# A change to a kernel

A Trainium2 kernel in raw Bass. Each change is traced through the code before it is run; then its result is given, and at the end why.

## The inputs

From the reference program:

~~~python
kernel_name = 'mk_adj_preln_d1_adj_r2_d87f23'
_drawn_inputs = setup_inputs
def setup_inputs(seed: int=0):
    np.random.seed(seed)
    _w = jnp.asarray
    def _rec_inputs():
        import jax
        import jax.numpy as jnp
        _gk = jax.random.key(seed)
        x = -0.0002928 + 1 * jax.random.normal(jax.random.fold_in(_gk, 1), (4096, 512), jnp.float32)
        _a = jax.random.bernoulli(jax.random.fold_in(_gk, 2), 0.000976562, (4096, 4096))
        _a = jnp.logical_or(_a, jnp.swapaxes(_a, -1, -2))
        _a = jnp.logical_or(_a, jnp.eye(4096, dtype=bool))
        _af = _a.astype(jnp.float32)
        adj = _af
        return (x, adj)
    x, adj = _rec_inputs()
    def _L0_gnn_setup():
        import jax, jax.numpy as jnp
        import numpy as np
        import math
        SENT_DIM = 512
        N_SENT = 2048
        key = jax.random.key(seed)
        ks = jax.random.split(key, 8)
        D = SENT_DIM
        s = 1.0 / math.sqrt(D)
        return {'sent_embed': jax.random.normal(ks[0], (N_SENT, D), dtype=jnp.float32), 'adj_tensor': jax.random.randint(ks[1], (N_SENT, N_SENT), 0, 2).astype(jnp.float32), 'W_q': jax.random.uniform(ks[2], (D, D), jnp.float32, -s, s), 'b_q': jax.random.uniform(ks[3], (D,), jnp.float32, -s, s), 'W_k': jax.random.uniform(ks[4], (D, D), jnp.float32, -s, s), 'b_k': jax.random.uniform(ks[5], (D,), jnp.float32, -s, s), 'W_v': jax.random.uniform(ks[6], (D, D), jnp.float32, -s, s), 'b_v': jax.random.uniform(ks[7], (D,), jnp.float32, -s, s)}
    _L0_gnn_all = _L0_gnn_setup()
    _L0_gnn_in = {k: v for k, v in _L0_gnn_all.items() if k in ('W_q', 'b_q', 'W_k', 'b_k', 'W_v', 'b_v')}
    del _L0_gnn_all
    return {'x': x, 'adj': adj, 'L0_gnn_W_q': _L0_gnn_in['W_q'], 'L0_gnn_b_q': _L0_gnn_in['b_q'], 'L0_gnn_W_k': _L0_gnn_in['W_k'], 'L0_gnn_b_k': _L0_gnn_in['b_k'], 'L0_gnn_W_v': _L0_gnn_in['W_v'], 'L0_gnn_b_v': _L0_gnn_in['b_v']}
def setup_inputs(seed=0):
    import zlib
    import numpy as np
    out = dict(_drawn_inputs(seed))
    spreads = {}
    factors = {'L0_gnn_W_q': 5.579,
     'L0_gnn_b_q': 8.0,
     'L0_gnn_W_k': 5.623,
     'L0_gnn_b_k': 8.0,
     'L0_gnn_b_v': 3.31}
    for name, (base, spread) in spreads.items():
        noise = np.random.default_rng([zlib.crc32(name.encode()), seed]).standard_normal(out[name].shape)
        drawn = base * np.exp(spread * noise) if base else spread * noise
        out[name] = jnp.asarray(drawn.astype(out[name].dtype))
    for name, factor in factors.items():
        out[name] = (out[name] * factor).astype(out[name].dtype)
    return out
~~~

## The kernel

This version passes the check below. Parts that the changes do not touch are left out, as marked.

~~~python
from contextlib import ExitStack
import concourse.bass as bass
from concourse import mybir
F32 = mybir.dt.float32
F16 = mybir.dt.float16
I32 = mybir.dt.int32
ALU = mybir.AluOpType
ACT = mybir.ActivationFunctionType
AX_X = mybir.AxisListType.X
ABSMAX = bass.bass_isa.ReduceOp.absmax
P = 128
NODES = 4096
DIM = 512
KC = DIM // P
TILES = NODES // P
CHUNK = 512
CHUNKS = NODES // CHUNK
BLOCKS = CHUNK // P
QUARTERS = 4
GROUP = 4
GROUPS = TILES // GROUP
EPS = 1e-5
SCALE = 1.0 / DIM ** 0.5
MASKED = -10000.0
# ... lines 25 to 29 left out
def adj_preln_attention(nc, x, adj, wq, bq, wk, bk, wv, bv, out):
    ctx = ExitStack()
    with ctx:
        def sb(name, shape, dt):
            return ctx.enter_context(nc.sbuf_tensor(name, shape, dt))
# ... lines 35 to 40 left out
        rows = sb("rows", [P, TILES, DIM], F32)
        v_pair = rows[:, :, :].bitcast(F16)
        ring = [sb(f"ring{u}", [P, NODES], F32) for u in range(2)]
        m_hi = sb("m_hi", [P, KC, DIM], F16)
        m_lo = sb("m_lo", [P, KC, DIM], F16)
# ... lines 46 to 51 left out
        t_rows = sb("t_rows", [P, DIM], F32)
        u_all = sb("u_all", [P, DIM], F32)
        x_again = [sb(f"x_again{u}", [P, DIM], F32) for u in range(2)]
        o_rows = [sb(f"o_rows{u}", [P, DIM], F32) for u in range(2)]
        ident = sb("ident", [P, P], F32)
        s_all = sb("s_all", [P, TILES], F32)
        s_tile = [sb(f"s_tile{u}", [P, 1], F32) for u in range(2)]
# ... lines 59 to 69 stand in the diff
        gain = sb("gain", [P, 1], F32)
        neg_gain = sb("neg_gain", [P, 1], F32)
        gain_inv = sb("gain_inv", [P, 1], F32)
        masked_at = sb("masked_at", [P, 1], F32)
        out_gain = sb("out_gain", [P, 1], F32)
# ... lines 75 to 118 stand in the diff
        stored = [sem("stored_a"), sem("stored_b")]
        class At:
            def __init__(self, half, u):
                self.half, self.u, self.n = half, u, half * 2 + u
            def back(self, k=1):
                d = self.u - k
# ... lines 125 to 130 stand in the diff
                eng.wait_ge(s, value)
        def wide(ap3, n):
            if known(n):
# ... lines 134 to 139 left out
        def tile_of(ap3, n, a, b):
            if known(n):
                return ap3[:, n, a:b]
            return ap3[:, bass.ds(n, 1), a:b].rearrange("p o d -> p (o d)")
        block = ctx.enter_context(nc.Block())
        @block.sync
        def _(sp):
            sp.dma_start(wv_sb, wv.rearrange("(k p) n -> p k n", p=P)).then_inc(S["wv_loaded"], 16)
            sp.dma_start(bv_all[:, :], bv.rearrange("(o n) -> o n", o=1).partition_broadcast(P)
                         .rearrange("p o n -> p (o n)")).then_inc(S["bv_loaded"], 16)
            for j, b in enumerate((bq, bk)):
                sp.dma_start(b_cols[:, j, :], b.rearrange("(k p) -> p k", p=P),
                             allow_slow_non_contiguous=True).then_inc(S["bias_loaded"], 16)
            sp.dma_start(wq_sb, wq.rearrange("(k p) n -> p k n", p=P)).then_inc(S["wqk_loaded"], 16)
# ... lines 154 to 174 stand in the diff
                row, row_back, row_next = start(at.n - 2), start(at.n - 1), start(at.n + 1)
                for q in range(QUARTERS):
                    if has_next:
                        if prev:
                            after(sp, "p_ready", CHUNKS * at.back().n + 2 * q + 2)
# ... lines 180 to 192 stand in the diff
            step(At(1, 1))
            with sp.Fori(2, TILES // 2 - 1) as i:
                step(At(i, 0))
                step(At(i, 1))
            last = TILES // 2 - 1
# ... lines 198 to 201 left out
            for u in range(2):
                sp.wait_ge(stored[u], 16 * (TILES // 2))
        @block.gpsimd
        def _(pool):
            nc.gpsimd.memset(ident[:, :], 0.0).then_inc(S["ident_zero"], 1)
            nc.gpsimd.memset(zeros[:, :], 0.0).then_inc(S["zeros_ready"], 1)
            pool.wait_ge(S["ident_zero"], 1)
            nc.gpsimd.affine_select(out=ident[:, :], in_=ident[:, :], compare_op=ALU.not_equal, fill=1.0,
                                    base=0, pattern=[[-1, P]], channel_multiplier=1
                                    ).then_inc(S["ident_ready"], 1)
            for k in range(2):
# ... lines 213 to 234 stand in the diff
            pe.wait_ge(S["wv_loaded"], 16)
            for k in range(KC):
                for e in range(KC):
# ... lines 238 to 284 stand in the diff
                                       start=(k == 0 and j == 0), stop=(k == KC - 1 and j == 2))
                mm.then_inc(S["t_ready"], 1)
            def transpose_t(at):
                after(pe, "t_copied", at.n + 1)
                after(pe, "tT_lo_ready", at.n)
                for k in range(KC):
                    mm = pe.transpose(tT_bank[:, k, :], t_rows[:, k * P:(k + 1) * P], ident[:, :])
                mm.then_inc(S["tT_ready"], 1)
            def scores(at, c):
# ... lines 294 to 297 left out
                for k in range(KC):
                    for j, (a, b) in enumerate(((tT_hi, hT_hi), (tT_hi, hT_lo), (tT_lo, hT_hi))):
                        mm = pe.matmul(z_bank[c % 2][:, :], a[at.u][:, k, :], b[:, k, span],
                                       start=(k == 0 and j == 0), stop=(k == KC - 1 and j == 2))
                mm.then_inc(S["z_ready"], 1)
            def transpose_p(at, c):
                after(pe, "p_ready", CHUNKS * at.n + c + 1)
                after(pe, "pT_lo_ready", CHUNKS * at.n + c - 1)
                for b in range(BLOCKS):
                    mm = pe.transpose(pT_bank[c % 2][:, b, :], probs[c % 2][:, b * P:(b + 1) * P], ident[:, :])
# ... lines 308 to 314 stand in the diff
                    for s, (a, off) in enumerate(((pT_hi, 0), (pT_hi, DIM), (pT_lo, 0))):
                        mm = pe.matmul(o_bank[at.u][:, :], a[c % 2][:, b, :], v_pair[:, j, off:off + DIM],
                                       start=(c == 0 and b == 0 and s == 0),
                                       stop=(c == CHUNKS - 1 and b == BLOCKS - 1 and s == 2))
                mm.then_inc(S["pv_done"], 1)
            def step(at, own=True, prev=True, older=True, fold=True):
                for c in range(CHUNKS):
                    if own:
                        scores(at, c)
                    if prev:
                        transpose_p(at.back(), c)
                    if c == 0 and older:
                        weigh_v(at.back(2), CHUNKS - 1)
                    if c > 0 and prev:
                        weigh_v(at.back(), c - 1)
                    if c == 2 and fold:
# ... lines 331 to 342 stand in the diff
            with pe.Fori(1, TILES // 2 - 1) as i:
                step(At(i, 0))
                step(At(i, 1))
            last = TILES // 2 - 1
            step(At(last, 0))
            step(At(last, 1), fold=False)
            step(At(last + 1, 0), own=False, fold=False)
            weigh_v(At(last, 1), CHUNKS - 1)
        @block.scalar
# ... lines 352 to 388 stand in the diff
            def exp(at, c):
                if c == 0:
                    after(act, "max_ready", at.n + 1)
                after(act, "pT_ready", CHUNKS * at.n + c - 1)
                nc.scalar.activation(probs[c % 2][:, :], ring[at.u][:, c * CHUNK:(c + 1) * CHUNK], ACT.Exp,
                                     bias=neg_max[at.u][:, 0:1], scale=gain[:, 0:1],
                                     accum_out=sums[at.u][:, c:c + 1]).then_inc(S["p_ready"], 1)
            def high_p(at, c):
                after(act, "pT_ready", CHUNKS * at.n + c + 1)
# ... lines 398 to 433 stand in the diff
            seq = [0]
            def link(ins):
                seq[0] += 1
                ins.then_inc(S["scale_seq"], 1)
                dve.wait_ge(S["scale_seq"], seq[0])
            def flat(ap3):
                return ap3.rearrange("p k n -> p (k n)")
            def magnitude(k):
                after(dve, "mag_reduced", k + 1)
                link(v.tensor_reduce(top[k][:, :], mag_all[k][:, :], AX_X, ALU.max))
                link(v.tensor_scalar(top[k][:, :], top[k][:, :], TINY, None, ALU.max))
                link(v.tensor_scalar(up_inv[k][:, :].bitcast(I32), top[k][:, :].bitcast(I32), EXPONENT, None,
                                     ALU.bitwise_and))
# ... lines 447 to 452 stand in the diff
                for k in range(KC):
# ... lines 454 to 572 stand in the diff
                after(dve, "tT_hi_ready", at.n + 1)
                v.tensor_tensor(tT_lo[at.u][:, :, :], tT_bank[:, :, :], tT_hi[at.u][:, :, :], ALU.subtract
                                ).then_inc(S["tT_lo_ready"], 1)
            def mask(at, c):
# ... lines 577 to 583 left out
                v.scalar_tensor_tensor(out=part, in0=z_bank[c % 2][:, :], scalar=s_tile[at.u][:, 0:1], in1=part,
                                       op0=ALU.add, op1=ALU.mult).then_inc(S["scored"], 1)
# ... lines 586 to 596 left out
            def finish_max(at):
                after(dve, "masked", CHUNKS * at.n + CHUNKS)
                v.tensor_scalar(neg_max[at.u][:, :], run_max[at.u][:, CHUNKS - 1:CHUNKS], neg_gain[:, 0:1], None,
                                ALU.mult).then_inc(S["max_ready"], 1)
# ... lines 601 to 605 left out
            def row_gain(at):
                after(dve, "p_ready", CHUNKS * at.n + CHUNKS)
                v.tensor_reduce(row_sum[:, :], sums[at.u][:, :], AX_X, ALU.add).then_inc(S["sum_ready"], 1)
                after(dve, "sum_ready", at.n + 1)
                v.reciprocal(row_inv[:, :], row_sum[:, :]).then_inc(S["inv_ready"], 1)
# ... lines 611 to 641 stand in the diff
    import concourse.bacc as _bacc
    from concourse import mybir as _mybir
# ... lines 644 to 654 left out
~~~

## The check

Each version is built for the chip and then run in the instruction-level simulator with its race detector on. The run must end, and the outputs must be finite and agree with the reference within bounds. A version can fail by a data race, a semaphore race, a deadlock, NaN or inf, wrong values, a read of memory that it has not written, or a refusal by the build. The simulator fills memory that was never written with NaN and refuses most reads of bytes that still belong to an earlier tile. The race detector takes semaphore waits and drains, with what follows from them, as order. Queue order serves between TensorE's matmuls and transposes, except in the row-tile case below; on another engine it does not order a compute instruction's write after an earlier compute instruction's read, whatever the distance. It also counts as data races, when nothing orders them, two engines on one PSUM bank and 32-partition quadrant, reads included; two matmuls from different row tiles of one tiling mode into one bank and quadrant; and two Pool instructions in which different Q7 cores both read or both write the same 16 partitions, the cores being counted from each operand's start partition. A wait on an engine's compute instruction covers its earlier compute instructions. Most reads of SBUF or PSUM bytes last written under another tensor's name are refused, padding included.

## Change 1, to the kernel above

~~~diff
--- before.py
+++ after.py
@@ -59,11 +59,14 @@
         run_max = [sb(f"run_max{u}", [P, CHUNKS], F32) for u in range(2)]
         neg_max = [sb(f"neg_max{u}", [P, 1], F32) for u in range(2)]
         sums = [sb(f"sums{u}", [P, CHUNKS], F32) for u in range(2)]
+        bv_all = sb("bv_all", [P, DIM], F32)
         row_sum = sb("row_sum", [P, 1], F32)
         row_inv = sb("row_inv", [P, 1], F32)
         row_out = [sb(f"row_out{u}", [P, 1], F32) for u in range(2)]
-        mag = [sb(f"mag{k}", [P, 4], F32) for k in range(2)]
-        mag_all = [sb(f"mag_all{k}", [P, 4], F32) for k in range(2)]
+        mag_v = sb("mag_v", [P, KC], F32)
+        mag_m = sb("mag_m", [P, KC + 1], F32)
+        mag = [mag_v, mag_m]
+        mag_all = [sb("mag_all_v", [P, KC], F32), sb("mag_all_m", [P, KC + 1], F32)]
         top = [sb(f"top{k}", [P, 1], F32) for k in range(2)]
         up = [sb(f"up{k}", [P, 1], F32) for k in range(2)]
         up_inv = [sb(f"up_inv{k}", [P, 1], F32) for k in range(2)]
@@ -75,44 +78,47 @@
         bq_bk = sb("bq_bk", [P, 1], F32)
         b_cols = sb("b_cols", [P, 2, KC], F32)
         zeros = sb("zeros", [P, P], F32)
-        stats = sb("stats", [P, GROUP, 6], F32)
+        stats = sb("stats", [P, 6], F32)
         mean_var = sb("mean_var", [P, GROUP, 2], F32)
-        var_eps = sb("var_eps", [P, GROUP], F32)
-        std = sb("std", [P, GROUP], F32)
-        rstd = sb("rstd", [P, GROUP], F32)
+        mean = sb("mean", [P, TILES], F32)
+        var_eps = sb("var_eps", [P, TILES], F32)
+        root = sb("root", [P, TILES], F32)
+        rstd = sb("rstd", [P, TILES], F32)
         newton = sb("newton", [P, GROUP], F32)
-        wq_sb = ring[1][:, 0:KC * DIM].rearrange("p (k n) -> p k n", k=KC)
-        wk_sb = ring[1][:, KC * DIM:2 * KC * DIM].rearrange("p (k n) -> p k n", k=KC)
-        m_f32 = ring[0][:, 0:KC * DIM].rearrange("p (k n) -> p k n", k=KC)
-        wv_sb = ring[0][:, KC * DIM:2 * KC * DIM].rearrange("p (k n) -> p k n", k=KC)
-        wvT_hi = sb("wvT_hi", [P, KC, DIM], F16)
+        half = KC * DIM
+        wv_sb = ring[0][:, 0:half].rearrange("p (k n) -> p k n", k=KC)
+        wk_sb = ring[0][:, half:2 * half].rearrange("p (k n) -> p k n", k=KC)
+        wq_sb = ring[1][:, 0:half].rearrange("p (k n) -> p k n", k=KC)
+        wvT = ring[1][:, half:2 * half].bitcast(F16).rearrange("p (s k n) -> p s k n", s=2, k=KC)
+        wvT_hi, wvT_lo = wvT[:, 0], wvT[:, 1]
+        m_f32 = rows[:, TILES - GROUP:TILES, :]
         w_all = penalty[0]
         dot_waste = penalty[1]
-        bv_all = t_rows
-        b_wide = x_again[0][:, :].rearrange("p (k n) -> p k n", k=KC)
-        bk_wide = x_again[1][:, :].rearrange("p (k n) -> p k n", k=KC)
+        b_wide, bk_wide = (x_again[u][:, :].rearrange("p (k n) -> p k n", k=KC) for u in range(2))
+        normal = x_again
         v_f32 = o_rows
-        wvT_lo = sb("wvT_lo", [P, KC, DIM], F16)
         z_bank = [pb(f"z{u}", [P, CHUNK]) for u in range(2)]
         pT_bank = [pb(f"pT{u}", [P, BLOCKS, P]) for u in range(2)]
         o_bank = [pb(f"o{u}", [P, DIM]) for u in range(2)]
         t_bank = pb("t", [P, DIM])
         tT_bank = pb("tT", [P, KC, P])
-        m_bank = [z_bank[0], z_bank[1], o_bank[0], o_bank[1]]
-        wvT_bank = [pT_bank[0], pT_bank[1], t_bank[:, :].rearrange("p (k n) -> p k n", k=KC), tT_bank]
+        wvT_bank = [pT_bank[0][:, :, :], pT_bank[1][:, :, :],
+                    t_bank[:, :].rearrange("p (k n) -> p k n", k=KC), tT_bank[:, :, :]]
+        m_bank = [b.rearrange("p k n -> p (k n)") for b in wvT_bank]
         hT_bank = pT_bank
         v_bank = z_bank
         names = """wv_loaded wqk_loaded bias_loaded bv_loaded x_loaded x_back_a x_back_b
-            ident_zero ident_ready zeros_ready credits
+            ident_zero ident_ready zeros_ready
             wvT_ready wide_ready m_ready bias_products_ready
             m_copied u_copied w_copied bqbk_copied mag_ready mag_reduced scale_seq scales_ready
-            wvT_scaled_hi wvT_scaled_lo m_scaled_hi m_scaled_lo bv_scaled u_scaled
-            stats_seq var_ready std_ready normed hT_ready hT_hi_ready hT_lo_ready dots_done
-            v_ready v_summed v_hi_ready v_lo_ready s_all_ready
+            wvT_scaled_hi wvT_scaled_lo m_scaled_hi m_scaled_lo u_scaled
+            stats_ready aggregated var_ready root_ready inv_root newton_seq rstd_ready
+            normed hT_ready hT_hi_ready hT_lo_ready dots_done
+            v_ready v_copied v_lo_ready s_all_ready
             t_ready t_copied tT_ready tT_hi_ready tT_lo_ready s_tile_ready
             z_ready scored penalised masked max_ready
             p_ready pT_ready pT_hi_ready pT_lo_ready o_ready pv_done
-            sum_ready inv_ready row_out_ready relu_done added""".split()
+            sum_ready inv_ready row_out_ready o_scaled finished""".split()
         S = {n: sem(n) for n in names}
         adj_loaded = [[sem(f"adj_loaded{u}{q}") for q in range(QUARTERS)] for u in range(2)]
         x_back = [S["x_back_a"], S["x_back_b"]]
@@ -125,6 +131,8 @@
                 return At(self.half + d // 2, d % 2)
         def known(v):
             return isinstance(v, int)
+        def tile_in(g, j):
+            return At(g * (GROUP // 2) + j // 2, j % 2)
         def after(eng, name, value):
             s = S[name] if isinstance(name, str) else name
             if not known(value) or value > 0:
@@ -154,21 +162,21 @@
             sp.dma_start(wk_sb, wk.rearrange("(k p) n -> p k n", p=P)).then_inc(S["wqk_loaded"], 16)
             x_groups = x.rearrange("(g t p) d -> g p t d", t=GROUP, p=P)
             sp.dma_start(rows[:, 0:GROUP, :], x_groups[0]).then_inc(S["x_loaded"], 16)
-            with sp.Fori(1, GROUPS) as g:
+            with sp.Fori(1, GROUPS - 1) as g:
                 first = sp.snap(g * GROUP)
                 sp.wait_ge(S["x_loaded"], 16 * g)
                 sp.dma_start(rows[:, bass.ds(first, GROUP), :],
                              x_groups[bass.ds(g, 1)].rearrange("o p t d -> (o p) t d")
                              ).then_inc(S["x_loaded"], 16)
+            sp.wait_ge(S["x_loaded"], 16 * (GROUPS - 1))
+            after(sp, "m_scaled_lo", KC)
+            sp.dma_start(rows[:, TILES - GROUP:TILES, :], x_groups[GROUPS - 1]).then_inc(S["x_loaded"], 16)
             def start(n):
                 return n * P if known(n) else sp.snap(n * P)
             def load_adj(at, row, q):
                 w = NODES // QUARTERS
                 sp.dma_start(ring[at.u][:, q * w:(q + 1) * w],
                              adj[bass.ds(row, P), q * w:(q + 1) * w]).then_inc(adj_loaded[at.u][q], 16)
-            after(sp, "m_scaled_lo", 1)
-            after(sp, "m_scaled_hi", 1)
-            after(sp, "wvT_ready", KC)
             for q in range(QUARTERS):
                 load_adj(At(0, 0), 0, q)
             def step(at, has_next=True, stores=True, prev=True, reload=True):
@@ -180,13 +188,14 @@
                         load_adj(at.back(-1), row_next, q)
                     if q == 1 and stores:
                         done = at.back(2)
-                        after(sp, "added", done.n + 1)
+                        after(sp, "finished", done.n + 1)
                         sp.dma_start(out[bass.ds(row, P), :], o_rows[done.u][:, :]).then_inc(stored[done.u], 16)
                     if q == 2 and reload:
                         m = at.back()
-                        after(sp, "added", m.n - 1)
+                        after(sp, "finished", m.n - 1)
                         sp.dma_start(x_again[m.u][:, :], x[bass.ds(row_back, P), :]).then_inc(x_back[m.u], 16)
-            after(sp, "bias_products_ready", 1)
+            after(sp, "v_ready", TILES)
+            after(sp, "dots_done", TILES)
             step(At(0, 0), prev=False, stores=False, reload=False)
             step(At(0, 1), stores=False)
             step(At(1, 0))
@@ -213,22 +222,14 @@
                 after(pool, "mag_ready", k + 1)
                 nc.gpsimd.partition_all_reduce(mag_all[k][:, :], mag[k][:, :], P, ABSMAX
                                                ).then_inc(S["mag_reduced"], 1)
-            def v_low(at):
-                after(pool, "v_hi_ready", at.n + 1)
+            def low_v(at):
+                after(pool, "v_copied", at.n + 1)
                 nc.gpsimd.tensor_tensor(tile_of(v_pair, at.n, DIM, 2 * DIM), v_f32[at.u][:, :],
                                         tile_of(v_pair, at.n, 0, DIM), ALU.subtract
                                         ).then_inc(S["v_lo_ready"], 1)
             with pool.Fori(0, TILES // 2) as i:
-                v_low(At(i, 0))
-                v_low(At(i, 1))
-            def add_x(at):
-                after(pool, "relu_done", at.n + 1)
-                after(pool, x_back[at.u], 16 * at.half + 16)
-                nc.gpsimd.tensor_tensor(o_rows[at.u][:, :], o_rows[at.u][:, :], x_again[at.u][:, :],
-                                        ALU.add).then_inc(S["added"], 1)
-            with pool.Fori(0, TILES // 2) as i:
-                add_x(At(i, 0))
-                add_x(At(i, 1))
+                low_v(At(i, 0))
+                low_v(At(i, 1))
         @block.tensor
         def _(pe):
             pe.wait_ge(S["ident_ready"], 1)
@@ -238,47 +239,39 @@
                     mm = pe.transpose(wvT_bank[k][:, e, :], wv_sb[:, e, k * P:(k + 1) * P], ident[:, :])
                 mm.then_inc(S["wvT_ready"], 1)
             pe.wait_ge(S["wqk_loaded"], 32)
+            pe.wait_ge(S["wide_ready"], 2 * KC)
+            for dst, lhs, rhs in ((o_bank[0], b_wide, wk_sb), (o_bank[1], bk_wide, wq_sb)):
+                for e in range(KC):
+                    pe.matmul(dst[:, :], lhs[:, e, :], rhs[:, e, :], start=(e == 0), stop=(e == KC - 1))
+            for e in range(KC):
+                mm = pe.matmul(z_bank[0][:, 0:1], bk_wide[:, e, :], b_cols[:, 0, e:e + 1],
+                               start=(e == 0), stop=(e == KC - 1))
+            mm.then_inc(S["bias_products_ready"], 1)
             for d in range(KC):
+                after(pe, "wvT_scaled_lo", d + 1)
                 for e in range(KC):
-                    mm = pe.matmul(m_bank[d][:, :], wq_sb[:, e, d * P:(d + 1) * P], wk_sb[:, e, :],
+                    mm = pe.matmul(m_bank[d], wq_sb[:, e, d * P:(d + 1) * P], wk_sb[:, e, :],
                                    start=(e == 0), stop=(e == KC - 1))
                 mm.then_inc(S["m_ready"], 1)
-            pe.wait_ge(S["wide_ready"], 8)
-            after(pe, "wvT_scaled_lo", KC)
-            after(pe, "wvT_scaled_hi", KC)
-            for dst, lhs, rhs in ((wvT_bank[2], b_wide, wk_sb), (wvT_bank[3], bk_wide, wq_sb)):
-                for e in range(KC):
-                    pe.matmul(dst.rearrange("p k n -> p (k n)") if dst is wvT_bank[2] else
-                              dst[:, :, :].rearrange("p k n -> p (k n)"), lhs[:, e, :], rhs[:, e, :],
-                              start=(e == 0), stop=(e == KC - 1))
-            for e in range(KC):
-                mm = pe.matmul(pT_bank[0][:, 0, 0:1], bk_wide[:, e, :], b_cols[:, 0, e:e + 1],
-                               start=(e == 0), stop=(e == KC - 1))
-            mm.then_inc(S["bias_products_ready"], 1)
             def transpose_h(at):
                 after(pe, "normed", at.n + 1)
+                if known(at.n):
+                    after(pe, "m_copied", min(at.n + 1, 2))
                 after(pe, "hT_lo_ready", at.n - 1)
                 for k in range(KC):
-                    mm = pe.transpose(hT_bank[at.u][:, k, :], tile_of(rows, at.n, k * P, (k + 1) * P),
+                    mm = pe.transpose(hT_bank[at.u][:, k, :], normal[at.u][:, k * P:(k + 1) * P],
                                       ident[:, :])
                 mm.then_inc(S["hT_ready"], 1)
             def project_v(at):
                 after(pe, "hT_lo_ready", at.n + 1)
-                after(pe, "v_summed", at.n - 1)
+                after(pe, "v_copied", at.n - 1)
                 for k in range(KC):
                     for j, (a, b) in enumerate(((hT_hi, wvT_hi), (hT_hi, wvT_lo), (hT_lo, wvT_hi))):
                         mm = pe.matmul(v_bank[at.u][:, :], cols(a, k, at.n), b[:, k, :],
                                        start=(k == 0 and j == 0), stop=(k == KC - 1 and j == 2))
                 mm.then_inc(S["v_ready"], 1)
-            after(pe, "bqbk_copied", 1)
-            after(pe, "m_copied", KC)
-            for n in range(TILES):
-                transpose_h(At(n // 2, n % 2))
-                if n:
-                    project_v(At((n - 1) // 2, (n - 1) % 2))
-            project_v(At(TILES // 2 - 1, 1))
             def fold_t(at):
-                after(pe, "tT_hi_ready", at.n)
+                after(pe, "t_copied", at.n)
                 for k in range(KC):
                     for j, (a, b) in enumerate(((hT_hi, m_hi), (hT_hi, m_lo), (hT_lo, m_hi))):
                         mm = pe.matmul(t_bank[:, :], cols(a, k, at.n), b[:, k, :],
@@ -308,7 +301,7 @@
                 mm.then_inc(S["pT_ready"], 1)
             def weigh_v(at, c):
                 if c == 0:
-                    after(pe, "relu_done", at.n - 1)
+                    after(pe, "o_scaled", at.n - 1)
                 after(pe, "pT_lo_ready", CHUNKS * at.n + c + 1)
                 for b in range(BLOCKS):
                     j = c * BLOCKS + b
@@ -331,12 +324,23 @@
                         fold_t(at.back(-1))
                     if c == 3 and fold:
                         transpose_t(at.back(-1))
-            after(pe, "w_copied", 1)
-            after(pe, "u_copied", 1)
-            after(pe, "m_scaled_lo", 1)
-            after(pe, "m_scaled_hi", 1)
-            fold_t(At(0, 0))
-            transpose_t(At(0, 0))
+            def group(g, fold=False):
+                for j in range(GROUP):
+                    at = tile_in(g, j)
+                    transpose_h(at)
+                    if not (known(at.n) and at.n == 0):
+                        project_v(at.back())
+                    if fold and j == 0:
+                        fold_t(At(0, 0))
+                    if fold and j == 1:
+                        transpose_t(At(0, 0))
+            after(pe, "bqbk_copied", 1)
+            group(0)
+            with pe.Fori(1, GROUPS - 1) as g:
+                group(g)
+            after(pe, "m_scaled_lo", KC)
+            group(GROUPS - 1, fold=True)
+            project_v(tile_in(GROUPS - 1, GROUP - 1))
             after(pe, "v_lo_ready", TILES)
             step(At(0, 0), prev=False, older=False)
             step(At(0, 1), older=False)
@@ -352,37 +356,44 @@
         def _(act):
             def flat(ap3):
                 return ap3.rearrange("p k n -> p (k n)")
+            after(act, "scales_ready", 1)
+            for k in range(KC):
+                nc.scalar.activation(wvT_hi[:, k, :], flat(wvT_bank[k]), ACT.Copy, scale=up[0][:, 0:1]
+                                     ).then_inc(S["wvT_scaled_hi"], 1)
+            def square_root(g):
+                after(act, "var_ready", g + 1)
+                span = slice(g * GROUP, (g + 1) * GROUP) if known(g) else bass.ds(g * GROUP, GROUP)
+                nc.scalar.activation(root[:, span], var_eps[:, span], ACT.Sqrt).then_inc(S["root_ready"], 1)
+            square_root(0)
+            square_root(1)
             for d in range(KC):
                 after(act, "m_ready", d + 1)
-                nc.scalar.copy(m_f32[:, d, :], m_bank[d][:, :]).then_inc(S["m_copied"], 1)
-            after(act, "scales_ready", 1)
-            for k in range(KC):
-                b = wvT_bank[k] if k == 2 else wvT_bank[k][:, :, :]
-                nc.scalar.activation(wvT_hi[:, k, :], flat(b), ACT.Copy, scale=up[0][:, 0:1]
-                                     ).then_inc(S["wvT_scaled_hi"], 1)
-            def root(g):
-                after(act, "var_ready", g + 1)
-                nc.scalar.activation(std[:, :], var_eps[:, :], ACT.Sqrt).then_inc(S["std_ready"], 1)
+                nc.scalar.copy(m_f32[:, d, :], m_bank[d]).then_inc(S["m_copied"], 1)
             def high_h(at):
                 after(act, "hT_ready", at.n + 1)
                 nc.scalar.activation(wide(hT_hi, at.n), hT_bank[at.u][:, :, :], ACT.Relu
                                      ).then_inc(S["hT_hi_ready"], 1)
-            def high_v(at):
-                after(act, "v_summed", at.n + 1)
-                nc.scalar.copy(tile_of(v_pair, at.n, 0, DIM), v_f32[at.u][:, :]).then_inc(S["v_hi_ready"], 1)
-            for n in range(TILES):
-                if n % GROUP == 0 and n == 0:
-                    root(0)
-                high_h(At(n // 2, n % 2))
-                if n == 0:
-                    after(act, "scales_ready", 2)
-                    nc.scalar.activation(flat(m_hi[:, :, :]), flat(m_f32), ACT.Copy, scale=up[1][:, 0:1]
-                                         ).then_inc(S["m_scaled_hi"], 1)
-                if n:
-                    high_v(At((n - 1) // 2, (n - 1) % 2))
-                if n % GROUP == GROUP - 2 and n // GROUP + 1 < GROUPS:
-                    root(n // GROUP + 1)
-            high_v(At(TILES // 2 - 1, 1))
+            def copy_v(at):
+                after(act, "v_ready", at.n + 1)
+                nc.scalar.copy(tile_of(v_pair, at.n, 0, DIM), v_bank[at.u][:, :])
+                after(act, "v_lo_ready", at.n - 1)
+                nc.scalar.copy(v_f32[at.u][:, :], v_bank[at.u][:, :]).then_inc(S["v_copied"], 1)
+            def high_m(k):
+                after(act, "scales_ready", 2)
+                nc.scalar.activation(m_hi[:, k, :], m_f32[:, k, :], ACT.Copy, scale=up[1][:, 0:1]
+                                     ).then_inc(S["m_scaled_hi"], 1)
+            def group(g, roots=True, own_m=False, own_t=False):
+                for j in range(GROUP):
+                    at = tile_in(g, j)
+                    high_h(at)
+                    if not (known(at.n) and at.n == 0):
+                        copy_v(at.back())
+                    if own_m:
+                        high_m(j)
+                    if j == 0 and roots:
+                        square_root(g + 1)
+                    if own_t and j == 2:
+                        high_t(At(0, 0))
             def high_t(at):
                 after(act, "tT_ready", at.n + 1)
                 nc.scalar.copy(tT_hi[at.u][:, :, :], tT_bank[:, :, :]).then_inc(S["tT_hi_ready"], 1)
@@ -398,36 +409,27 @@
                 after(act, "pv_done", CHUNKS * at.n + c - 1)
                 nc.scalar.mul(pT_hi[c % 2][:, :, :], pT_bank[c % 2][:, :, :], P_SCALE
                               ).then_inc(S["pT_hi_ready"], 1)
-            def relu_out(at):
-                after(act, "pv_done", CHUNKS * at.n + CHUNKS)
-                after(act, "row_out_ready", at.n + 1)
-                after(act, stored[at.u], 16 * at.half)
-                nc.scalar.activation(o_rows[at.u][:, :], o_bank[at.u][:, :], ACT.Relu,
-                                     scale=row_out[at.u][:, 0:1]).then_inc(S["relu_done"], 1)
-            def step(at, prev=True, older=True, fold=True):
+            def step(at, prev=True, fold=True):
                 for c in range(CHUNKS):
                     if c == 4 and fold:
                         high_t(at.back(-1))
                     if prev:
                         exp(at.back(), c)
-                    if c == 1 and older:
-                        relu_out(at.back(2))
-                    if prev:
                         high_p(at.back(), c)
-            high_t(At(0, 0))
-            after(act, "v_lo_ready", TILES)
-            step(At(0, 0), prev=False, older=False)
-            step(At(0, 1), older=False)
-            step(At(1, 0))
-            step(At(1, 1))
-            with act.Fori(2, TILES // 2 - 1) as i:
+            group(0, roots=False, own_m=True)
+            with act.Fori(1, GROUPS - 1) as g:
+                group(g)
+            group(GROUPS - 1, roots=False, own_t=True)
+            copy_v(tile_in(GROUPS - 1, GROUP - 1))
+            step(At(0, 0), prev=False)
+            step(At(0, 1))
+            with act.Fori(1, TILES // 2 - 1) as i:
                 step(At(i, 0))
                 step(At(i, 1))
             last = TILES // 2 - 1
             step(At(last, 0))
             step(At(last, 1), fold=False)
             step(At(last + 1, 0), fold=False)
-            relu_out(At(last, 1))
         @block.vector
         def _(dve):
             v = nc.vector
@@ -447,6 +449,37 @@
                 link(v.tensor_scalar(up_inv[k][:, :], up_inv[k][:, :], 1.0 / HEADROOM, None, ALU.mult))
                 v.reciprocal(up[k][:, :], up_inv[k][:, :]).then_inc(S["scales_ready"], 1)
                 after(dve, "scales_ready", k + 1)
+            def row_stats(n):
+                v.bn_stats(stats[:, :], tile_of(rows, n, 0, DIM)).then_inc(S["stats_ready"], 1)
+            def aggregate(n, j):
+                after(dve, "stats_ready", n + 1)
+                v.bn_aggr(mean_var[:, j, :], stats[:, :]).then_inc(S["aggregated"], 1)
+            def group_span(g):
+                return slice(g * GROUP, (g + 1) * GROUP) if known(g) else bass.ds(g * GROUP, GROUP)
+            def group_var(g):
+                after(dve, "aggregated", GROUP * g + GROUP)
+                v.tensor_copy(mean[:, group_span(g)], mean_var[:, :, 0])
+                v.tensor_scalar(var_eps[:, group_span(g)], mean_var[:, :, 1], EPS, None, ALU.add
+                                ).then_inc(S["var_ready"], 1)
+            def group_rstd(g):
+                r, span = rstd[:, group_span(g)], group_span(g)
+                after(dve, "root_ready", g + 1)
+                v.reciprocal(r, root[:, span]).then_inc(S["inv_root"], 1)
+                after(dve, "inv_root", g + 1)
+                v.tensor_tensor(newton[:, :], r, r, ALU.mult).then_inc(S["newton_seq"], 1)
+                after(dve, "newton_seq", 2 * g + 1)
+                v.scalar_tensor_tensor(out=newton[:, :], in0=newton[:, :], scalar=-0.5, in1=var_eps[:, span],
+                                       op0=ALU.mult, op1=ALU.mult).then_inc(S["newton_seq"], 1)
+                after(dve, "newton_seq", 2 * g + 2)
+                v.scalar_tensor_tensor(out=r, in0=newton[:, :], scalar=1.5, in1=r,
+                                       op0=ALU.add, op1=ALU.mult).then_inc(S["rstd_ready"], 1)
+            def normalise(at):
+                n = slice(at.n, at.n + 1) if known(at.n) else bass.ds(at.n, 1)
+                after(dve, "hT_ready", at.n - 1)
+                v.tensor_scalar(normal[at.u][:, :], tile_of(rows, at.n, 0, DIM), mean[:, n], rstd[:, n],
+                                ALU.subtract, ALU.mult).then_inc(S["normed"], 1)
+            def largest(dst, src):
+                return v.tensor_reduce(dst, src, AX_X, ALU.max, apply_absolute_value=True)
             dve.wait_ge(S["zeros_ready"], 1)
             dve.wait_ge(S["bias_loaded"], 32)
             for j, w in enumerate((b_wide, bk_wide)):
@@ -454,119 +487,91 @@
                     v.tensor_scalar(w[:, k, :], zeros[:, :], b_cols[:, j, k:k + 1], None, ALU.add
                                     ).then_inc(S["wide_ready"], 1)
             dve.wait_ge(S["wv_loaded"], 16)
-            dve.wait_ge(S["bv_loaded"], 16)
-            v.tensor_reduce(mag[0][:, 0:1], flat(wv_sb), AX_X, ALU.max)
-            v.tensor_reduce(mag[0][:, 1:2], flat(wv_sb), AX_X, ALU.min)
-            v.tensor_reduce(mag[0][:, 2:3], bv_all[:, :], AX_X, ALU.max)
-            link(v.tensor_reduce(mag[0][:, 3:4], bv_all[:, :], AX_X, ALU.min))
-            v.tensor_scalar(mag[0][:, 2:4], mag[0][:, 2:4], 1.0 / DIM, None, ALU.mult
-                            ).then_inc(S["mag_ready"], 1)
+            for k in range(KC):
+                last = largest(mag_v[:, k:k + 1], wv_sb[:, k, :])
+            last.then_inc(S["mag_ready"], 1)
             magnitude(0)
-            v.tensor_scalar(bv_all[:, :], bv_all[:, :], up[0][:, 0:1], None, ALU.mult
-                            ).then_inc(S["bv_scaled"], 1)
             v.tensor_scalar(out_gain[:, :], up_inv[0][:, :], 1.0 / P_SCALE, None, ALU.mult)
             for k in range(KC):
                 after(dve, "wvT_scaled_hi", k + 1)
-                b = wvT_bank[k] if k == 2 else wvT_bank[k][:, :, :]
-                v.scalar_tensor_tensor(out=wvT_lo[:, k, :], in0=flat(b), scalar=up[0][:, 0:1],
+                v.scalar_tensor_tensor(out=wvT_lo[:, k, :], in0=flat(wvT_bank[k]), scalar=up[0][:, 0:1],
                                        in1=wvT_hi[:, k, :], op0=ALU.mult, op1=ALU.subtract
                                        ).then_inc(S["wvT_scaled_lo"], 1)
-            dve.wait_ge(S["bias_products_ready"], 1)
-            v.tensor_copy(w_all[:, :], flat(tT_bank[:, :, :])).then_inc(S["w_copied"], 1)
-            v.tensor_copy(bq_bk[:, :], pT_bank[0][:, 0, 0:1]).then_inc(S["bqbk_copied"], 1)
-            v.tensor_copy(u_all[:, :], t_bank[:, :]).then_inc(S["u_copied"], 1)
-            dve.wait_ge(S["u_copied"], 1)
-            after(dve, "m_copied", KC)
-            v.tensor_reduce(mag[1][:, 0:1], flat(m_f32), AX_X, ALU.max)
-            v.tensor_reduce(mag[1][:, 1:2], flat(m_f32), AX_X, ALU.min)
-            v.tensor_reduce(mag[1][:, 2:3], u_all[:, :], AX_X, ALU.max)
-            link(v.tensor_reduce(mag[1][:, 3:4], u_all[:, :], AX_X, ALU.min))
-            v.tensor_scalar(mag[1][:, 2:4], mag[1][:, 2:4], 1.0 / DIM, None, ALU.mult
-                            ).then_inc(S["mag_ready"], 1)
-            STATS = 6
-            def row_stats(g):
+            for g in range(2):
                 after(dve, "x_loaded", 16 * g + 16)
                 for j in range(GROUP):
-                    ins = v.bn_stats(stats[:, j, :], tile_of(rows, g * GROUP + j, 0, DIM))
-                ins.then_inc(S["stats_seq"], 1)
-                after(dve, "stats_seq", STATS * g + 1)
-                for j in range(GROUP):
-                    ins = v.bn_aggr(mean_var[:, j, :], stats[:, j, :])
-                ins.then_inc(S["stats_seq"], 1)
-                after(dve, "stats_seq", STATS * g + 2)
-                v.tensor_scalar(var_eps[:, :], mean_var[:, :, 1], EPS, None, ALU.add
-                                ).then_inc(S["var_ready"], 1)
-            def row_rstd(g):
-                after(dve, "std_ready", g + 1)
-                v.reciprocal(rstd[:, :], std[:, :]).then_inc(S["stats_seq"], 1)
-                after(dve, "stats_seq", STATS * g + 3)
-                v.tensor_tensor(newton[:, :], rstd[:, :], rstd[:, :], ALU.mult).then_inc(S["stats_seq"], 1)
-                after(dve, "stats_seq", STATS * g + 4)
-                v.scalar_tensor_tensor(out=newton[:, :], in0=newton[:, :], scalar=-0.5, in1=var_eps[:, :],
-                                       op0=ALU.mult, op1=ALU.mult).then_inc(S["stats_seq"], 1)
-                after(dve, "stats_seq", STATS * g + 5)
-                v.scalar_tensor_tensor(out=rstd[:, :], in0=newton[:, :], scalar=1.5, in1=rstd[:, :],
-                                       op0=ALU.add, op1=ALU.mult).then_inc(S["stats_seq"], 1)
-                after(dve, "stats_seq", STATS * g + 6)
-            def normalise(g):
-                for j in range(GROUP):
-                    r = tile_of(rows, g * GROUP + j, 0, DIM)
-                    v.tensor_scalar(r, r, mean_var[:, j, 0:1], rstd[:, j:j + 1], ALU.subtract, ALU.mult
-                                    ).then_inc(S["normed"], 1)
+                    row_stats(GROUP * g + j)
+                    aggregate(GROUP * g + j, j)
+                group_var(g)
+            group_rstd(0)
+            group_rstd(1)
+            dve.wait_ge(S["bias_products_ready"], 1)
+            after(dve, "rstd_ready", 1)
+            normalise(At(0, 0))
+            v.tensor_copy(w_all[:, :], o_bank[1][:, :]).then_inc(S["w_copied"], 1)
+            v.tensor_copy(bq_bk[:, :], z_bank[0][:, 0:1]).then_inc(S["bqbk_copied"], 1)
+            v.tensor_copy(u_all[:, :], o_bank[0][:, :]).then_inc(S["u_copied"], 1)
+            dve.wait_ge(S["u_copied"], 1)
+            largest(mag_m[:, KC:KC + 1], u_all[:, :])
+            for k in range(KC):
+                after(dve, "m_copied", k + 1)
+                last = largest(mag_m[:, k:k + 1], m_f32[:, k, :])
+            link(last)
+            v.tensor_scalar(mag_m[:, KC:KC + 1], mag_m[:, KC:KC + 1], 1.0 / DIM, None, ALU.mult
+                            ).then_inc(S["mag_ready"], 1)
+            magnitude(1)
+            link(v.tensor_scalar(gain[:, :], up_inv[1][:, :], SCALE, None, ALU.mult))
+            v.tensor_scalar(neg_gain[:, :], gain[:, :], -1.0, None, ALU.mult)
+            link(v.reciprocal(gain_inv[:, :], gain[:, :]))
+            v.tensor_scalar(masked_at[:, :], gain_inv[:, :], MASKED, None, ALU.mult)
+            v.tensor_scalar(u_all[:, :], u_all[:, :], up[1][:, 0:1], None, ALU.mult
+                            ).then_inc(S["u_scaled"], 1)
             def row_dot(at):
                 after(dve, "normed", at.n + 1)
-                v.scalar_tensor_tensor(out=dot_waste[:, :], in0=tile_of(rows, at.n, 0, DIM), scalar=0.0,
+                at_n = slice(at.n, at.n + 1) if known(at.n) else bass.ds(at.n, 1)
+                v.scalar_tensor_tensor(out=dot_waste[:, :], in0=normal[at.u][:, :], scalar=0.0,
                                        in1=w_all[:, :], op0=ALU.max, op1=ALU.mult,
-                                       accum_out=s_all[:, at.n:at.n + 1]).then_inc(S["dots_done"], 1)
+                                       accum_out=s_all[:, at_n]).then_inc(S["dots_done"], 1)
             def low_h(at):
                 after(dve, "hT_hi_ready", at.n + 1)
                 v.scalar_tensor_tensor(out=wide(hT_lo, at.n), in0=hT_bank[at.u][:, :, :], scalar=0.0,
                                        in1=wide(hT_hi, at.n), op0=ALU.max, op1=ALU.subtract
                                        ).then_inc(S["hT_lo_ready"], 1)
-            def sum_v(at):
-                after(dve, "v_ready", at.n + 1)
-                after(dve, "v_lo_ready", at.n - 1)
-                v.tensor_tensor(v_f32[at.u][:, :], v_bank[at.u][:, :], bv_all[:, :], ALU.add
-                                ).then_inc(S["v_summed"], 1)
-            dve.wait_ge(S["bv_scaled"], 1)
-            dve.wait_ge(S["w_copied"], 1)
-            row_stats(0)
-            row_rstd(0)
-            for n in range(TILES):
-                g = n // GROUP
-                if n % GROUP == 0:
-                    normalise(g)
-                low_h(At(n // 2, n % 2))
-                row_dot(At(n // 2, n % 2))
-                if n:
-                    sum_v(At((n - 1) // 2, (n - 1) % 2))
-                if n % GROUP == GROUP - 2 and g + 1 < GROUPS:
-                    row_stats(g + 1)
-                if n % GROUP == GROUP - 1 and g + 1 < GROUPS:
-                    row_rstd(g + 1)
-                if n == 0:
-                    magnitude(1)
-                    link(v.tensor_scalar(gain[:, :], up_inv[1][:, :], SCALE, None, ALU.mult))
-                    v.tensor_scalar(neg_gain[:, :], gain[:, :], -1.0, None, ALU.mult)
-                    link(v.reciprocal(gain_inv[:, :], gain[:, :]))
-                    v.tensor_scalar(masked_at[:, :], gain_inv[:, :], MASKED, None, ALU.mult)
-                    v.tensor_scalar(u_all[:, :], u_all[:, :], up[1][:, 0:1], None, ALU.mult
-                                    ).then_inc(S["u_scaled"], 1)
-                if n == 1:
-                    after(dve, "m_scaled_hi", 1)
-                    v.scalar_tensor_tensor(out=flat(m_lo[:, :, :]), in0=flat(m_f32), scalar=up[1][:, 0:1],
-                                           in1=flat(m_hi[:, :, :]), op0=ALU.mult, op1=ALU.subtract
-                                           ).then_inc(S["m_scaled_lo"], 1)
-            sum_v(At(TILES // 2 - 1, 1))
-            after(dve, "dots_done", TILES)
-            v.tensor_scalar(s_all[:, :], s_all[:, :], bq_bk[:, 0:1], up[1][:, 0:1], ALU.add, ALU.mult
-                            ).then_inc(S["s_all_ready"], 1)
-            dve.wait_ge(S["s_all_ready"], 1)
-            dve.wait_ge(S["u_scaled"], 1)
+            def low_m(k):
+                after(dve, "m_scaled_hi", k + 1)
+                v.scalar_tensor_tensor(out=m_lo[:, k, :], in0=m_f32[:, k, :], scalar=up[1][:, 0:1],
+                                       in1=m_hi[:, k, :], op0=ALU.mult, op1=ALU.subtract
+                                       ).then_inc(S["m_scaled_lo"], 1)
+            def group(g, stats_too=True, roots=True, own_m=False, own_t=False, more=True):
+                for j in range(GROUP):
+                    at = tile_in(g, j)
+                    if stats_too:
+                        if j == 0:
+                            after(dve, "x_loaded", 16 * g + 48)
+                        row_stats(at.n + 2 * GROUP)
+                    low_h(at)
+                    if stats_too:
+                        aggregate(at.n + 2 * GROUP, j)
+                    if j < GROUP - 1 or more:
+                        if j == GROUP - 1:
+                            after(dve, "rstd_ready", g + 2)
+                        normalise(at.back(-1))
+                    row_dot(at)
+                    if j == 1 and roots:
+                        group_rstd(g + 1)
+                    if own_m:
+                        low_m(j)
+                    if own_t and j == 1:
+                        copy_t(At(0, 0))
+                    if own_t and j == 2:
+                        low_t(At(0, 0))
+                if stats_too:
+                    group_var(g + 2)
             def copy_t(at):
                 after(dve, "t_ready", at.n + 1)
                 after(dve, "tT_ready", at.n)
                 v.tensor_tensor(t_rows[:, :], t_bank[:, :], u_all[:, :], ALU.add).then_inc(S["t_copied"], 1)
+            def copy_s(at):
                 col = s_all[:, at.n:at.n + 1] if known(at.n) else s_all[:, bass.ds(at.n, 1)]
                 v.tensor_copy(s_tile[at.u][:, :], col).then_inc(S["s_tile_ready"], 1)
             def low_t(at):
@@ -611,31 +616,61 @@
                 after(dve, "inv_ready", at.n + 1)
                 v.tensor_tensor(row_out[at.u][:, :], row_inv[:, :], out_gain[:, :], ALU.mult
                                 ).then_inc(S["row_out_ready"], 1)
-            def step(at, own=True, prev=True, fold=True):
+            def finish(at):
+                after(dve, stored[at.u], 16 * at.half)
+                after(dve, "row_out_ready", at.n + 1)
+                after(dve, "pv_done", CHUNKS * at.n + CHUNKS)
+                v.scalar_tensor_tensor(out=o_rows[at.u][:, :], in0=o_bank[at.u][:, :],
+                                       scalar=row_out[at.u][:, 0:1], in1=bv_all[:, :],
+                                       op0=ALU.mult, op1=ALU.add).then_inc(S["o_scaled"], 1)
+                after(dve, x_back[at.u], 16 * at.half + 16)
+                after(dve, "o_scaled", at.n + 1)
+                v.scalar_tensor_tensor(out=o_rows[at.u][:, :], in0=o_rows[at.u][:, :], scalar=0.0,
+                                       in1=x_again[at.u][:, :], op0=ALU.max, op1=ALU.add
+                                       ).then_inc(S["finished"], 1)
+            def step(at, own=True, prev=True, fold=True, older=True):
                 for c in range(CHUNKS):
                     if c == 3 and fold:
                         copy_t(at.back(-1))
+                        copy_s(at.back(-1))
                     if own:
                         mask(at, c)
                         if c == CHUNKS - 1:
                             finish_max(at)
                     if prev:
                         low_p(at.back(), c)
+                    if c == 1 and older:
+                        finish(at.back(2))
                     if c == 4 and fold:
                         low_t(at.back(-1))
                 if prev:
                     row_gain(at.back())
-            copy_t(At(0, 0))
-            low_t(At(0, 0))
-            step(At(0, 0), prev=False)
-            step(At(0, 1))
-            with dve.Fori(1, TILES // 2 - 1) as i:
+            dve.wait_ge(S["w_copied"], 1)
+            dve.wait_ge(S["u_scaled"], 1)
+            group(0, roots=False, own_m=True)
+            with dve.Fori(1, GROUPS - 2) as g:
+                group(g)
+            group(GROUPS - 2, stats_too=False)
+            group(GROUPS - 1, stats_too=False, roots=False, own_t=True, more=False)
+            after(dve, "dots_done", TILES)
+            v.tensor_scalar(s_all[:, :], s_all[:, :], bq_bk[:, 0:1], up[1][:, 0:1], ALU.add, ALU.mult
+                            ).then_inc(S["s_all_ready"], 1)
+            dve.wait_ge(S["s_all_ready"], 1)
+            copy_s(At(0, 0))
+            dve.wait_ge(S["bv_loaded"], 16)
+            after(dve, "v_lo_ready", TILES)
+            step(At(0, 0), prev=False, older=False)
+            step(At(0, 1), older=False)
+            step(At(1, 0))
+            step(At(1, 1))
+            with dve.Fori(2, TILES // 2 - 1) as i:
                 step(At(i, 0))
                 step(At(i, 1))
             last = TILES // 2 - 1
             step(At(last, 0))
             step(At(last, 1), fold=False)
             step(At(last + 1, 0), own=False, fold=False)
+            finish(At(last, 1))
 _INS = ["x", "adj", "L0_gnn_W_q", "L0_gnn_b_q", "L0_gnn_W_k", "L0_gnn_b_k", "L0_gnn_W_v", "L0_gnn_b_v"]
 def kernel(**inputs):
     import numpy as _np
~~~

### Trace

1. The diff, hunk by hunk.
- SBUF: `bv_all` becomes a tensor of its own. `mag`/`mag_all` become [P,4] and [P,5]. `stats` shrinks from [P,GROUP,6] to [P,6]. `mean`, `var_eps`, `root`, `rstd` span all 32 tiles.
- Views: `wv_sb`/`wk_sb` sit in ring[0], `wq_sb` and the fp16 pair `wvT` in ring[1], `m_f32` in rows tiles 28..31, and `normal` is `x_again`. `m_bank` now equals the four `wvT_bank` banks.
- Semaphores: new `stats_ready`, `aggregated`, `root_ready`, `inv_root`, `newton_seq`, `rstd_ready`, `v_copied`, `o_scaled`, `finished`. The old `stats_seq`, `relu_done`, `added` and others go.
- Sync: the last x group waits for `m_scaled_lo` 4. The ring[0] adjacency loads follow it. The ring[1] loads wait for `v_ready` 32 and `dots_done` 32.
- Pool: `low_v` replaces `v_low`; `add_x` goes.
- TensorE: bias products come before M, into o_bank[0], o_bank[1] and z_bank[0]. Transposes read `normal`. The loop goes by groups.
- ScalarE: square roots run ahead, `copy_v` writes V high and `v_f32`, `high_m` works per k, `relu_out` goes.
- VectorE: per-tile `row_stats`/`aggregate`, per-group `group_var`/`group_rstd`, `normalise` into `normal`, per-k `low_m`, and `finish` for the output.

2. Space and views. Two fp16 tensors of 4 KiB each per partition go; `bv_all` (2 KiB) and about half a KiB of statistics come. The total falls. The `wvT` view is 2048 fp32 = 4096 fp16 = 2×4×512, so the rearrangement fits. Closed.

3. Start-up cycle? VectorE makes `wide_ready` 8 and `mag_ready` 1. Pool reduces. `scales_ready` 1 lets ScalarE write `wvT_hi`, and VectorE writes `wvT_lo`. VectorE then runs statistics for x groups 0 and 1 (`x_loaded` 16, 32), which sync loads without waiting for M. `var_ready` 1 and 2 release both roots on ScalarE before it waits for `m_ready`. TensorE has its `wide_ready` 8, then `wvT_scaled_lo` d+1 for each M bank. No cycle.

4. Could x group 7 overwrite M, or wait for ever? `m_f32` is read by `largest`, `high_m` and `low_m`. Sync waits for `m_scaled_lo` 4, which follows all of them. `low_m(3)` is in group 0 at j = 3, while VectorE's largest need in group 0 is `x_loaded` 48, three loads. Group 5 needs 16·5+48 = 128, eight loads, by then released. Closed.

5. PSUM reuse. M into `wvT_bank[d]` waits for `wvT_scaled_lo` d+1, after both readers. `transpose_h` of tiles 0 and 1 waits for `m_copied` 1 and 2. `fold_t` into `t_bank` comes after `m_scaled_lo` 4, later than the copy of bank 2. `project_v(0)` into z_bank[0] is behind `bqbk_copied`. o_bank is first rewritten by `weigh_v`, long after `u_copied`. Closed.

6. Who writes `normal` first? b_wide and bk_wide live in `x_again`; `dve.wait_ge(S["bias_products_ready"], 1)` precedes `normalise(At(0, 0))`, so TensorE has finished reading. The bytes stay under the `x_again` names. Closed.

7. The single `stats` buffer. The VectorE lines are
`v.bn_stats(stats[:, :], ...).then_inc(S["stats_ready"], 1)`,
`after(dve, "stats_ready", n + 1)` and
`v.bn_aggr(mean_var[:, j, :], stats[:, :]).then_inc(S["aggregated"], 1)`.
First trips at g = 0: `row_stats(0)` writes stats, `stats_ready` is 1, VectorE waits for 1, `aggregate(0)` reads stats, and `row_stats(1)` writes the same 24 bytes. Does anything order that write after that read? The wait on `stats_ready` 1 stands before `aggregate(0)`. The wait on `aggregated` is in `group_var(0)`, for 4, after `row_stats(3)`. Between `aggregate(0)` and `row_stats(1)` there is no wait at all. The check states that queue order on an engine other than TensorE does not order a write after an earlier read. The later wait on `stats_ready` 2 is behind the write, so it cannot help. The pairs 1→2 and 2→3 are the same, and 5→6, 6→7 repeat it. At 3→4, `group_var(0)` waits for `aggregated` 4, so that one is ordered.

8. Does hardware behaviour supply the missing order? The Trainium skill, on the Vector engine, describes a DRAIN after each op but warns that it is a start-to-start gap and not a data-visibility fence. The race detector takes semaphore waits and explicit drains; none is here. The removed code had one stats slot per j, four `bn_stats` in a row, a wait, four `bn_aggr`, then a wait on `STATS * g + 2` before the next group's write. The narrowed buffer has dropped that protection. This is an unordered read and write on every schedule.

9. The steady loop. At g = 1, j = 0: `row_stats(12)`, `low_h(4)`, `aggregate(12)`, `normalise(5)`, `row_dot(4)`, then j = 1 begins with `row_stats(13)`. After `aggregate(12)` come waits on `hT_ready` 4 and `normed` 5. Tile 4's normalisation was issued before `aggregate(12)`, so neither wait covers it. The same fault recurs here. At j = 1 `group_rstd` waits on `inv_root`, whose instruction follows `aggregate`, so the next pair is ordered.

10. `mean_var` against `group_var`. `aggregate(4)` rewrites column 0 after `group_var(0)` read it. Its wait on `stats_ready` 5 concerns `row_stats(4)`, issued after `group_var(0)`, so the earlier read is covered. Closed.

11. `normal` against `row_dot`. With statistics on, `aggregate`'s wait on a later `row_stats` covers the previous `row_dot`. In group 6 `stats_too` is false: `row_dot(24)` reads normal[0], then `low_h(25)` waits for `hT_hi_ready` 26, and `normalise(26)` waits for `hT_ready` 25 and writes normal[0]. The chain to `hT_hi_ready` 26 passes through `normed` 26, and `normalise(25)` was issued before `row_dot(24)`. The TensorE waits on `hT_lo_ready` 24 and `v_copied` reach only earlier work. Nothing covers `row_dot(24)`, so this is a second, later race of the same kind.

12. V and the output. `copy_v` waits `v_lo_ready` n-1 before rewriting `v_f32`; the Pool waits for `v_copied`, which covers both ScalarE copies. `finish` waits for `stored`, `row_out_ready` and `pv_done`, then `o_scaled` before rereading `o_rows`. The x reload waits `finished` m.n-1, two tiles back. The bias after normalisation by the row sum is equivalent, since weights sum to one. Closed.

13. Weighing. Start-up, aliases and PSUM reuse close. The earliest fault is `row_stats(1)` writing `stats` with only queue order after `aggregate(0)`'s read, in the prologue, on any schedule. The `normal` race in group 6 comes later. The forecast is a data race reported on `stats`.

Verdict before the run: it fails with a data race (chance of passing: 5 in 100).

### Result

The version failed with a data race.

~~~text
PsumBankConflict: PSUM bank conflict (core 0): Activation READ(pT0) and the earlier PE WRITE(pT0) both use PSUM bank 2, partitions 0-31, and nothing orders them: the earlier instruction is PE instruction #4 and engine Activation is only synchronized with PE instructions through #0.
Prior Instruction I-334 :  PE Matmult out=[dt.float32@pT0_set+384:[[512, 128], [1, 128]]] in=[dt.float32@ident_set:[[128, 128], [1, 128]], dt.float32@ring0_set+1536:[[4096, 128], [1, 128]]] start_tensor_calc=True stop_tensor_calc=True is_transpose=True tile_size=(128, 128) tile_position=(0, 0)  update:S[wvT_ready]++1
Current Instruction I-2600 : ACT Activation wait:S[scales_ready]>=1 out=[dt.float16@ring1_set+4096:[[8192, 128], [1, 512]]] in=[dt.float32@pT0_set:[[512, 128], [1, 512]], 0, dt.float32@up0_set:[[1, 128], [1, 1]], 0] func=ActivationFunctionType.Copy  update:S[wvT_scaled_hi]++1
~~~

## Trying a fix

The message sets ScalarE's first `wvT_hi` copy, which reads pT0 after `scales_ready` 1, against PE instruction #4, the transpose of `wv_sb` that writes pT0 at offset 384 and raises `wvT_ready`. `scales_ready` 1 comes from VectorE's `largest` over `wv_sb` and the Pool reduction, neither of which needs TensorE. The change removed the earlier `m_ready` waits on ScalarE, which stood behind the transposes in queue order. The copy needs `wvT_ready` k+1 for bank k; placed there, it also orders VectorE's `wvT_lo` through `wvT_scaled_hi`. Steps 7 and 9 rightly found that `stats` is rewritten after an uncovered `bn_aggr`, and step 11 the same for `normal` after `row_dot`. These need `aggregated` n before `row_stats(n)` and `dots_done` n-1 before `normalise` of tile n.

~~~diff
--- before.py
+++ after.py
@@ -359,4 +359,5 @@
             after(act, "scales_ready", 1)
             for k in range(KC):
+                after(act, "wvT_ready", k + 1)
                 nc.scalar.activation(wvT_hi[:, k, :], flat(wvT_bank[k]), ACT.Copy, scale=up[0][:, 0:1]
                                      ).then_inc(S["wvT_scaled_hi"], 1)
@@ -451,4 +452,5 @@
                 after(dve, "scales_ready", k + 1)
             def row_stats(n):
+                after(dve, "aggregated", n)
                 v.bn_stats(stats[:, :], tile_of(rows, n, 0, DIM)).then_inc(S["stats_ready"], 1)
             def aggregate(n, j):
@@ -477,4 +479,5 @@
                 n = slice(at.n, at.n + 1) if known(at.n) else bass.ds(at.n, 1)
                 after(dve, "hT_ready", at.n - 1)
+                after(dve, "dots_done", at.n - 1)
                 v.tensor_scalar(normal[at.u][:, :], tile_of(rows, at.n, 0, DIM), mean[:, n], rstd[:, n],
                                 ALU.subtract, ALU.mult).then_inc(S["normed"], 1)
~~~

Each added wait names work already issued or independent of the waiter. TensorE transposes need only `wv_loaded` and `ident_ready`; `aggregated` n counts tiles 0 to n-1; `dots_done` n-1 ends at the `row_dot` that last read the same `normal` buffer, issued before it. No cycle and no new space arise. The remaining risk is a later fault that the early stop hid, in left-out lines or in the output stage, where the recount found none. Chance of passing: 80 in 100.

The patched version failed with a data race.

~~~text
RaceCondition: Single-core race (core 0)
WRITE(penalty1) without proper synchronization with prior op WRITE(penalty1) which is DVE instruction #252, but this WRITE is only synchronized with DVE instructions through #251.
Prior Instruction I-3608 : DVE TensorScalarPtr wait:S[normed]>=31 out=[dt.float32@penalty1_set:[[512, 128], [1, 512]], dt.float32@s_all_set+30:[[32, 128], [1, 1]]] in=[dt.float32@x_again0_set:[[512, 128], [1, 512]], 0, dt.float32@penalty0_set:[[512, 128], [1, 512]]] op0=AluOpType.max reverse0=False op1=AluOpType.mult reverse1=False apply_transpose=False is_tensor_scalar_addr=False is_scalar_tensor_tensor=True is_tensor_tensor_scan=False negate_second_output=False  update:S[dots_done]++1
[cut]
~~~

### A second try, on top of the first

The first try's faults are gone, but it fell short: another race of the same family, hidden until now, shows in `row_dot`. Prior instruction #252 waits for `normed` 31, so it is `row_dot` of tile 30, writing `dot_waste`, which is penalty1. The current instruction is cut off. Recounting gives `row_dot` of tile 31: its `normed` 32 is raised by `normalise` of tile 31, issued directly before #252, hence #251. For earlier tiles, `normalise` of tile n+1 now waits for `dots_done` n before `row_dot` of tile n, so successive writes are ordered. The last group has `more=False` and omits that `normalise` at j = 3, leaving queue order alone. The mask writes stand behind `dots_done` 32. `row_dot` itself must wait for `dots_done` n, which covers every tile without relying on `normalise`.

~~~diff
--- before.py
+++ after.py
@@ -532,4 +532,5 @@
             def row_dot(at):
                 after(dve, "normed", at.n + 1)
+                after(dve, "dots_done", at.n)
                 at_n = slice(at.n, at.n + 1) if known(at.n) else bass.ds(at.n, 1)
                 v.scalar_tensor_tensor(out=dot_waste[:, :], in0=normal[at.u][:, :], scalar=0.0,
~~~

Before `row_dot` of tile n, exactly n increments of `dots_done` have been issued by tiles 0 to n-1, so the wait is met without a cycle, and it orders each write of `dot_waste` after the one before. Other reused buffers were recounted for a write after a write: `v_f32`, `stats`, `newton`, `row_out` and `o_rows` each have a covering wait. What remains is a fault in the attention steps, which this run had not reached. Chance of passing: 82 in 100.

The patched version passed the check.

The run confirms that the kernel with both patches passes; it was not run on a chip. The patch cures the faults and keeps the change. No run tested the `stats` and `normal` waits alone. The first try's "removed the earlier `m_ready` waits" is false: they were moved below the `wvT_hi` reads. The second's "must wait" is too strong: alternating waste buffers would serve with the wait already in `normalise`.

## Why change 1 failed

The check needs an order between two engines on one bank and quadrant. Before the change, ScalarE's M copies stood ahead of the `wvT_hi` reads, and their `m_ready` waits covered the transposes. The change moved those copies below the reads.

The second fault is a write after a write on VectorE, for which the detector did not accept queue order. Before the change, `sum_v` followed each `row_dot` but tile 0's, behind which the waits in `magnitude(1)` served. ScalarE's `high_v` waited for its `v_summed` before the next `high_h`, and VectorE's next `low_h` waited for that. Moving V's copy to ScalarE removed this path.

The Trainium skill's PSUM page says the chip does not arbitrate: overlap raises `PSUM_COLLISION` and colliding reads mostly return wrong data. If timing lets the transposes and the reads meet, the chip can raise it and give wrong values (not run). `dot_waste` is never read, so the order of its writes cannot change the output; the second patch's wait is there for the check.

The trace in hindsight. The forecast of a data race was right, but by a cause other than the first reported. Step 7 decided it, on `stats`; the reported pair is the pT0 transpose and ScalarE's read.

Step 13 is false: "Start-up, aliases and PSUM reuse close. The earliest fault is `row_stats(1)`". Steps 3 and 5 checked cycles and bank rewrites, but not the first read of pT0.

Step 7's "5→6, 6→7 repeat it" leaves out 4→5, equally unordered.

The `stats` race and step 11's `normal` race follow from the printed rule, but neither message reports them. The patched version orders both, with waits on `aggregated` and `dots_done`.

Step 11 looked at `row_dot` only as a reader. Its writes of `dot_waste` also lost their order where the statistics stop, and the second message reports such a pair in the last group.

To carry over. When a change moves an engine's PSUM reads ahead of another block, list the waits that block carried and check that each first read still has a wait leading back to the TensorE writes of its bank. Do the same for scratch outputs that nobody reads, most of all in the last trip, where optional steps and their waits are left out.
